# Group norm, 2:4 sparse 3x3 convolution, bias and residual add

A Trainium2 kernel in raw Bass, and a series of changes to it. Each change is traced through the code, then its result is given.

The kernel normalizes 16 images over groups of 4 channels, keeps the two largest magnitudes of each 4, convolves with likewise sparsified 3x3 weights and adds bias and input. Images go through in 7 row chunks, two images at a time in the halves of `xs`; the gpsimd queue loads and stores them and splits the weights, while the sync queue loads the channel-block layout and moves each mask through DRAM. The vector queue computes statistics, thresholds, masked values and the row combinations in the two rings of `v16`; the scalar queue computes magnitudes, fp16 high parts, part of the sums and the PSUM evacuation. The tensor queue transposes the weights once and then accumulates each chunk in two sets of four PSUM banks. A prologue prepares the first chunks, `slots` then runs chunk `t` while chunks up to `t + 12` are prepared, and semaphores with cumulative counts order the queues.

## The reference

~~~python
import numpy as np
import jax
import jax.numpy as jnp
def _softmax(x, axis=-1):
    return jax.nn.softmax(x, axis=axis)
def _gelu(x):
    return jax.nn.gelu(x, approximate=True)
def _silu(x):
    return jax.nn.silu(x)
def _sigmoid(x):
    return jax.nn.sigmoid(x)
def _layernorm(x, axis=-1, eps=1e-5):
    m = jnp.mean(x, axis=axis, keepdims=True)
    v = jnp.var(x, axis=axis, keepdims=True)
    return (x - m) / jnp.sqrt(v + eps)
def _scatter_add(tgt, idx, src, axis=0):
    return tgt.at[idx].add(src)
def _segment_sum(src, seg, n):
    return jax.ops.segment_sum(src, seg, n)
kernel_name = 'mk_conv_preact_d1_conv_nchw128_7919fc'
def setup_inputs(seed: int = 0):
    np.random.seed(seed)
    _w = jnp.asarray
    def _rec_inputs():
        import jax
        import jax.numpy as jnp
        _gk = jax.random.key(seed)
        x = -0.0002091 + 1 * jax.random.normal(jax.random.fold_in(_gk, 1), (16, 128, 112, 112), jnp.float32)
        return x
    x = _rec_inputs()
    def _L0_conv_setup():
        import jax, jax.numpy as jnp
        import numpy as np
        BLOCK = 4
        KEEP = 2
        def nm_sparsify_last(t, m=BLOCK, n=KEEP):
            shape = t.shape
            b = t.reshape(-1, m)
            a = jnp.abs(b)
            topv, _ = jax.lax.top_k(a, n)
            thr = topv[:, n - 1:n]
            keep = (a >= thr) & (a != 0.0)
            return jnp.where(keep, b, 0.0).reshape(shape)
        def sparsify_input(x):
            xc = jnp.transpose(x, (0, 2, 3, 1))
            xc = nm_sparsify_last(xc)
            return jnp.transpose(xc, (0, 3, 1, 2))
        def sparsify_weight(w):
            wc = jnp.transpose(w, (0, 2, 3, 1))
            wc = nm_sparsify_last(wc)
            return jnp.transpose(wc, (0, 3, 1, 2))
        key = jax.random.key(seed)
        k1, k2, k3 = jax.random.split(key, 3)
        x = jax.random.normal(k1, (16, 128, 112, 112), dtype=jnp.float32)
        weight = jax.random.normal(k2, (128, 128, 3, 3), dtype=jnp.float32) * 0.05
        bias_p = jax.random.normal(k3, (128,), dtype=jnp.float32)
        return {'x': x, 'weight': weight, 'bias_p': bias_p}
    _L0_conv_all = _L0_conv_setup()
    _L0_conv_in = {k: v for k, v in _L0_conv_all.items() if k in ('weight', 'bias_p', )}
    del _L0_conv_all
    return {
        "x": x,
        "L0_conv_weight": _L0_conv_in["weight"],
        "L0_conv_bias_p": _L0_conv_in["bias_p"],
    }
def reference(x, L0_conv_weight, L0_conv_bias_p):
    import jax
    import jax.numpy as jnp
    def _L0_conv_ref(x, weight, bias_p):
        import jax, jax.numpy as jnp
        import numpy as np
        BLOCK = 4
        KEEP = 2
        def nm_sparsify_last(t, m=BLOCK, n=KEEP):
            shape = t.shape
            b = t.reshape(-1, m)
            a = jnp.abs(b)
            topv, _ = jax.lax.top_k(a, n)
            thr = topv[:, n - 1:n]
            keep = (a >= thr) & (a != 0.0)
            return jnp.where(keep, b, 0.0).reshape(shape)
        def sparsify_input(x):
            xc = jnp.transpose(x, (0, 2, 3, 1))
            xc = nm_sparsify_last(xc)
            return jnp.transpose(xc, (0, 3, 1, 2))
        def sparsify_weight(w):
            wc = jnp.transpose(w, (0, 2, 3, 1))
            wc = nm_sparsify_last(wc)
            return jnp.transpose(wc, (0, 3, 1, 2))
        xs = sparsify_input(x)
        ws = sparsify_weight(weight)
        out = jax.lax.conv_general_dilated(xs, ws, window_strides=(1, 1), padding=((1, 1), (1, 1)), lhs_dilation=(1, 1), rhs_dilation=(1, 1), dimension_numbers=('NCHW', 'OIHW', 'NCHW'), feature_group_count=1)
        return out + bias_p[None, :, None, None]
    def _gn(v, G=32, eps=1e-5):
        B_, C_, H_, W_ = v.shape
        g = v.reshape(B_, G, C_ // G, H_, W_)
        m = jnp.mean(g, axis=(2, 3, 4), keepdims=True)
        s = jnp.var(g, axis=(2, 3, 4), keepdims=True)
        return ((g - m) / jnp.sqrt(s + eps)).reshape(v.shape)
    def _ln_c(v, eps=1e-6):
        m = jnp.mean(v, axis=1, keepdims=True)
        s = jnp.var(v, axis=1, keepdims=True)
        return (v - m) / jnp.sqrt(s + eps)
    def _ln_t(v, eps=1e-5):
        m = jnp.mean(v, axis=-1, keepdims=True)
        s = jnp.var(v, axis=-1, keepdims=True)
        return (v - m) / jnp.sqrt(s + eps)
    def _to_tokens(v):
        B_, C_, H_, W_ = v.shape
        return v.reshape(B_, C_, H_ * W_).transpose(0, 2, 1)
    def _from_tokens(t, like):
        B_, C_, H_, W_ = like.shape
        return t.transpose(0, 2, 1).reshape(B_, C_, H_, W_)
    x = x + _L0_conv_ref(_gn(x), L0_conv_weight, L0_conv_bias_p)
    return x
_drawn_inputs = setup_inputs
def setup_inputs(seed=0):
    import zlib
    import numpy as np
    out = dict(_drawn_inputs(seed))
    spreads = {}
    factors = {}
    for name, (base, spread) in spreads.items():
        noise = np.random.default_rng([zlib.crc32(name.encode()), seed]).standard_normal(out[name].shape)
        drawn = base * np.exp(spread * noise) if base else spread * noise
        out[name] = jnp.asarray(drawn.astype(out[name].dtype))
    for name, factor in factors.items():
        out[name] = (out[name] * factor).astype(out[name].dtype)
    return out
~~~

## The kernel

This version passes the check below.

~~~python
from contextlib import ExitStack
import numpy as np
import concourse.bass as bass
from concourse import mybir
ALU = mybir.AluOpType
ACT = mybir.ActivationFunctionType
F32 = mybir.dt.float32
F16 = mybir.dt.float16
U32 = mybir.dt.uint32
U8 = mybir.dt.uint8
P = 128
IMAGES, H, W = 16, 112, 112
PIX = H * W
BLOCK = 4
GROUPS = P // BLOCK
TAPS = 9
EPS = 1e-5
CHUNKS = 7
CROWS = H // CHUNKS
CPIX = CROWS * W
QUARTERS = P // GROUPS
QPIX = CPIX // QUARTERS
PAIRS = CROWS // 2
QUADS = 2
QROWS = CROWS // QUADS
QP = QROWS // 2
TPIX = QP * W
BN = 448
BNS = CPIX // BN
DVE_STATS, ACT_STATS = (0, 4, 6), (1, 2, 3, 5)
XSCALE = 128.0
WSCALE = 4096.0
TINY = 2.0 ** -100
MSCALE = 2.0 ** -13
def conv_kernel(nc, x, weight, bias, ident, inject, avg_chan, avg_block, out):
    x_chan = x.rearrange("b c h w -> b c (h w)")
    out_chan = out.rearrange("b c h w -> b c (h w)")
    x_block = x.rearrange("b (g j) h w -> b g j (h w)", j=BLOCK)
    w_rows = weight.rearrange("o c kh kw -> o (c kh kw)")
    bias_col = bias.rearrange("(p a) -> p a", a=1)
    with ExitStack() as ctx:
        def sb(name, shape, dt):
            return ctx.enter_context(nc.sbuf_tensor(name, shape, dt))
        def sem(name):
            return ctx.enter_context(nc.semaphore(name))
        xs = sb("xs", [P, 2, PIX], F32)
        x16 = sb("x16", [P, 2, H + 2, W], F16)
        v16 = sb("v16", [P, 2, 4, 2, PAIRS, W], F16)
        m16 = sb("m16", [P, 2, TPIX], F16)
        xb = sb("xb", [P, BLOCK, QPIX], F32)
        tmp = sb("tmp", [P, BLOCK, QPIX], F32)
        mask_b = sb("mask_b", [P, BLOCK, QPIX], U8)
        mask_c = sb("mask_c", [P, CPIX], U8)
        z = sb("z", [P, CPIX], F32)
        stage = sb("stage", [P, CROWS, W], F32)
        w_hi = sb("w_hi", [P, TAPS, P], F16)
        w_lo = sb("w_lo", [P, 2, 3, P], F16)
        w_sum = sb("w_sum", [P, 2, 2, 3, P], F16)
        ident_s = sb("ident_s", [P, P], F16)
        inject_s = sb("inject_s", [P, 2, P], F16)
        avg_c = sb("avg_c", [P, P], F32)
        avg_b = sb("avg_b", [P, P], F32)
        bias_s = sb("bias_s", [P, 1], F32)
        w_pow = sb("w_pow", [P, 4], F32)
        NBN = 2 * BNS * len(DVE_STATS)
        NACT = len(ACT_STATS)
        tuples = sb("tuples", [P, NBN + NACT, 3], F32)
        act_sums = sb("act_sums", [P, 2, NACT], F32)
        shift = sb("shift", [P, 1], F32)
        tuple_tmp = sb("tuple_tmp", [P, 2, NACT], F32)
        junk = sb("junk", [P, CPIX], F16)
        cstat = sb("cstat", [P, 2], F32)
        small = sb("small", [P, 6], F32)
        params = sb("params", [P, 2, 3], F32)
        banks = ctx.enter_context(nc.psum_tensor("banks", [P, 2, 4, 512], F32))
        w_trans = banks[:, :, :, :].rearrange("p a b n -> p (a b) n").bitcast(F16)
        mean_c_ps = banks[:, 1, 3, TPIX:TPIX + 1]
        mean_b_ps = banks[:, 1, 3, TPIX + 1:TPIX + 2]
        var_ps = banks[:, 0, 3, TPIX:TPIX + 1]
        weight_space = v16[:, :, :, :, :, :].rearrange("p r v n h w -> p (r v n h w)").bitcast(F32)
        WN = P * TAPS
        def weight_view(start, n):
            return weight_space[:, start * WN // 2:start * WN // 2 + n]
        wraw, wabs, wmask, wsp = (weight_view(n, WN) for n in (0, 2, 4, 6))
        wmin, wmax = weight_view(8, WN // 2), weight_view(9, WN // 2)
        whr, wlr = (weight_view(n, WN // 2).bitcast(F16) for n in (10, 11))
        wlo32, outer = weight_view(2, WN), weight_view(8, WN // 3)
        wsum = [[weight_view(4 + n, WN // 2)[:, m * WN // 6:(m + 1) * WN // 6].bitcast(F16) for m in range(2)]
                for n in range(2)]
        by_tap = [v.rearrange("o (c t) -> o t c", t=TAPS) for v in (whr, wlr)]
        by_col = [[wsum[n][m].rearrange("o (c k) -> o k c", k=3) for m in range(2)] for n in range(2)]
        turned = [
            (0, [by_tap[0][:, n, :] for n in range(5)], w_hi[:, 0:5, :]),
            (1, [by_tap[0][:, n, :] for n in range(5, TAPS)], w_hi[:, 5:TAPS, :]),
            (2, [by_tap[1][:, n, :] for n in (0, 1, 2, 6, 7, 8)], w_lo[:, :, :, :].rearrange("p a k o -> p (a k) o")),
            (4, [by_col[0][m][:, k, :] for m in range(2) for k in range(3)],
             w_sum[:, 0].rearrange("p m k o -> p (m k) o")),
            (5, [by_col[1][m][:, k, :] for m in range(2) for k in range(3)],
             w_sum[:, 1].rearrange("p m k o -> p (m k) o"))]
        first_blocks = [xb[:, :, :], stage[:, :, :].rearrange("p h w -> p (h w)").rearrange("p (j n) -> p j n", j=BLOCK),
                        xs[:, 1, PIX - CPIX:PIX].rearrange("p (j n) -> p j n", j=BLOCK), xb[:, :, :]]
        consts_in = sem("consts_in")
        x_loaded = [[sem(f"x_loaded{p}{k}") for k in range(CHUNKS)] for p in range(2)]
        stored = [[sem(f"stored{p}{k}") for k in range(CHUNKS)] for p in range(2)]
        xb_loaded = sem("xb_loaded")
        early_loaded = [sem("early_loaded1"), sem("early_loaded2")]
        zeroed = sem("zeroed")
        w_step = sem("w_step")
        w_abs_done = sem("w_abs_done")
        w_sparse = sem("w_sparse")
        w_split = sem("w_split")
        w_ready = sem("w_ready")
        w_turned = sem("w_turned")
        w_kept = sem("w_kept")
        w_in = sem("w_in")
        first_done = sem("first_done")
        bn_done = sem("bn_done")
        shift_kept = sem("shift_kept")
        act_summed = sem("act_summed")
        mean_part = sem("mean_part")
        square_part = sem("square_part")
        tuples_done = sem("tuples_done")
        counts_set = sem("counts_set")
        chan_stats = sem("chan_stats")
        group_mean = sem("group_mean")
        mean_kept = sem("mean_kept")
        negmean_kept = sem("negmean_kept")
        mean_off = sem("mean_off")
        chan_var = sem("chan_var")
        group_var = sem("group_var")
        var_eps = sem("var_eps")
        root = sem("root")
        inv_root = sem("inv_root")
        root_twice = sem("root_twice")
        inv_twice = sem("inv_twice")
        scale_kept = sem("scale_kept")
        abs_done = sem("abs_done")
        pair_min = sem("pair_min")
        pair_max = sem("pair_max")
        max_of_min = sem("max_of_min")
        min_of_max = sem("min_of_max")
        thr_done = sem("thr_done")
        mask_done = sem("mask_done")
        mask_out_done = sem("mask_out_done")
        mask_moved = sem("mask_moved")
        z_done = sem("z_done")
        hi_done = sem("hi_done")
        lo_done = sem("lo_done")
        v_done = sem("v_done")
        m_done = sem("m_done")
        m_kept = sem("m_kept")
        quad_done = sem("quad_done")
        set_free = sem("set_free")
        stage_free = sem("stage_free")
        mask_dram = nc.dram_tensor("mask_dram", (QUARTERS, P * QPIX), U8).ap()
        mask_out = mask_dram.rearrange("q (g n) -> (q g) n", g=GROUPS)
        mask_in = mask_dram.rearrange("q (p n) -> p q n", n=QPIX)
        block = ctx.enter_context(nc.Block())
        def slots(eng, slot):
            def image(i, p):
                b = 2 * i + p
                for s in range(CHUNKS):
                    slot(i, b, p, s, CHUNKS * b + s)
            with eng.Fori(0, IMAGES // 2 - 1) as i:
                image(i, 0)
                image(i, 1)
            image(IMAGES // 2 - 1, 0)
            image(IMAGES // 2 - 1, 1)
        def exists(c):
            return not isinstance(c, int) or c < IMAGES * CHUNKS
        def ahead(i, p, s, n):
            m = CHUNKS * p + s + n
            return i + m // (2 * CHUNKS), m // CHUNKS % 2, m % CHUNKS
        def pix(k):
            return slice(k * CPIX, (k + 1) * CPIX)
        def rows(part, k):
            return x16[:, part, 1 + k * CROWS:1 + (k + 1) * CROWS, :].rearrange("p h w -> p (h w)")
        @block.sync
        def _(sp):
            def load_block(b, k, dst, done):
                for q in range(QUARTERS):
                    px = slice(k * CPIX + q * QPIX, k * CPIX + (q + 1) * QPIX)
                    sp.dma_start(dst[GROUPS * q:GROUPS * (q + 1), :, :], x_block[b, :, :, px]).then_inc(done, 16)
            def move_mask(c, following):
                sp.wait_ge(mask_done, c + 1)
                sp.dma_start(mask_out, mask_b[:, :, :].rearrange("p j n -> p (j n)")).then_inc(mask_out_done, 16)
                if following is not None:
                    load_block(*following, xb[:, :, :], xb_loaded)
                sp.wait_ge(mask_out_done, 16 * (c + 1))
                if isinstance(c, int) and c == 1:
                    sp.wait_ge(z_done, 1)
                sp.dma_start(mask_c[:, :].rearrange("p (q n) -> p q n", q=QUARTERS), mask_in).then_inc(mask_moved, 16)
            sp.dma_start(wraw, w_rows).then_inc(w_in, 16)
            sp.dma_start(bias_s[:, :], bias_col).then_inc(consts_in, 16)
            sp.dma_start(ident_s[:, :], ident).then_inc(consts_in, 16)
            sp.dma_start(inject_s[:, :, :], inject).then_inc(consts_in, 16)
            sp.dma_start(avg_c[:, :], avg_chan).then_inc(consts_in, 16)
            sp.dma_start(avg_b[:, :], avg_block).then_inc(consts_in, 16)
            sp.wait_ge(x_loaded[0][CHUNKS - 3], 16)
            load_block(0, 0, first_blocks[0], xb_loaded)
            load_block(0, 1, first_blocks[1], early_loaded[0])
            load_block(0, 2, first_blocks[2], early_loaded[1])
            move_mask(0, None)
            load_block(0, 3, xb[:, :, :], xb_loaded)
            sp.wait_ge(mask_moved, 16)
            move_mask(1, None)
            move_mask(2, None)
            move_mask(3, (0, 4))
            def slot(i, b, p, s, t):
                if exists(t + 4):
                    fi, fp, fk = ahead(i, p, s, 5)
                    move_mask(t + 4, (2 * fi + fp, fk) if exists(t + 5) else None)
            slots(sp, slot)
        @block.gpsimd
        def _(pool):
            def tap_row(v, n):
                return v.rearrange("o (c r k) -> o c r k", r=3, k=3)[:, :, n, :]
            steps = [0]
            def step(ins, wait=True):
                steps[0] += 1
                ins.then_inc(w_split, 1)
                if wait:
                    pool.wait_ge(w_split, steps[0])
            G = nc.gpsimd
            def split_weights():
                pool.wait_ge(w_sparse, 1)
                step(G.tensor_scalar(wsp, wsp, w_pow[:, 2:3], WSCALE, ALU.mult, ALU.mult))
                step(G.tensor_copy(whr, wsp))
                step(G.tensor_tensor(wlo32, wsp, whr, ALU.subtract))
                step(G.tensor_copy(wlr, wlo32))
            def sum_weights():
                outer3 = outer.rearrange("o (c k) -> o c k", k=3)
                for n, w in enumerate((wsp, wlo32)):
                    step(G.tensor_tensor(outer3, tap_row(w, 0), tap_row(w, 2), ALU.add))
                    for m, op in enumerate((ALU.add, ALU.subtract)):
                        step(G.tensor_tensor(wsum[n][m].rearrange("o (c k) -> o c k", k=3), outer3, tap_row(w, 1), op),
                             wait=m == 1)
                pool.sem_inc(w_ready, 1)
            def second_image(*chunks):
                for k in chunks:
                    pool.dma_start(xs[:, 1, pix(k)], x_chan[1, :, pix(k)]).then_inc(x_loaded[1][k], 16)
            for k in range(CHUNKS):
                pool.dma_start(xs[:, 0, pix(k)], x_chan[0, :, pix(k)]).then_inc(x_loaded[0][k], 16)
            nc.gpsimd.memset(x16[:, :, 0, :], 0.0).then_inc(zeroed, 1)
            nc.gpsimd.memset(x16[:, :, H + 1, :], 0.0).then_inc(zeroed, 1)
            for n in range(NACT):
                nc.gpsimd.memset(tuples[:, NBN + n, 0:1], float(CPIX)).then_inc(counts_set, 1)
            split_weights()
            pool.wait_ge(early_loaded[1], 64)
            second_image(0, 1)
            sum_weights()
            pool.wait_ge(mask_moved, 16)
            second_image(2)
            pool.wait_ge(mask_moved, 32)
            second_image(3, 4)
            pool.wait_ge(mask_moved, 48)
            second_image(5, 6)
            def slot(i, b, p, s, t):
                pool.wait_ge(stage_free, t + 2)
                pool.dma_start(out_chan[b, :, pix(s)], xs[:, p, pix(s)]).then_inc(stored[p][s], 16)
                if exists(t + 2 * CHUNKS):
                    pool.wait_ge(stored[p][s], 16 * (i + 1))
                    pool.dma_start(xs[:, p, pix(s)], x_chan[b + 2, :, pix(s)]).then_inc(x_loaded[p][s], 16)
            slots(pool, slot)
            for p in range(2):
                for k in range(CHUNKS):
                    pool.wait_ge(stored[p][k], 16 * (IMAGES // 2))
        @block.scalar
        def _(act):
            def absolute(c, i, p, k, blk=xb[:, :, :]):
                if isinstance(c, int) and c in (1, 2):
                    act.wait_ge(early_loaded[c - 1], 64)
                elif isinstance(c, int) and c == 0:
                    act.wait_ge(xb_loaded, 64)
                else:
                    act.wait_ge(xb_loaded, 64 * (c - 1))
                if k == 0:
                    act.wait_ge(negmean_kept, 2 * i + p + 1)
                nc.scalar.activation(blk, blk, ACT.Abs, bias=params[:, p, 1:2], scale=1.0).then_inc(abs_done, 1)
            def high(c, i, p, k):
                act.wait_ge(z_done, c + 1)
                if k == 0:
                    act.wait_ge(scale_kept, 2 * i + p + 1)
                nc.scalar.activation(rows(0, k), z[:, :], ACT.Copy, scale=params[:, p, 2:3]).then_inc(hi_done, 1)
            def square_root(n):
                act.wait_ge(var_eps, n + 1)
                nc.scalar.activation(small[:, 3:4], small[:, 2:3], ACT.Sqrt).then_inc(root, 1)
            def keep_m(t, q):
                act.wait_ge(m_done, QUADS * t + q + 1)
                nc.scalar.activation(m16[:, :, :], banks[:, q, 2:4, 0:TPIX], ACT.Copy,
                                     scale=MSCALE).then_inc(m_kept, 1)
            def evacuate(t, q):
                act.wait_ge(quad_done, QUADS * t + q + 1)
                if q == 0:
                    act.wait_ge(stage_free, t + 1)
                dst = stage[:, q * QROWS:(q + 1) * QROWS, :].rearrange("p (r e) w -> p e r w", e=2)
                src = banks[:, q, 0:2, 0:TPIX].rearrange("p e (r w) -> p e r w", w=W)
                nc.scalar.activation(dst, src, ACT.Identity, bias=bias_s[:, 0:1],
                                     scale=w_pow[:, 3:4]).then_inc(set_free, 1)
            def sums(i, p, k, square):
                n = ACT_STATS.index(k)
                if not square:
                    act.wait_ge(x_loaded[p][k], 16 * (i + 1))
                    if n == 0:
                        act.wait_ge(shift_kept, 2 * i + p + 1)
                before = 2 * (NACT * (2 * i + p) + n) + int(square)
                if not isinstance(before, int) or before > 0:
                    act.wait_ge(act_summed, before)
                nc.scalar.activation(junk[:, :], xs[:, p, pix(k)], ACT.Square if square else ACT.Identity,
                                     bias=shift[:, 0:1], scale=1.0,
                                     accum_out=act_sums[:, int(square), n:n + 1]).then_inc(act_summed, 1)
            act.sem_inc(set_free, 2)
            act.wait_ge(w_in, 16)
            nc.scalar.activation(wabs, wraw, ACT.Abs).then_inc(w_abs_done, 1)
            for k in ACT_STATS:
                sums(0, 0, k, False)
                sums(0, 0, k, True)
            absolute(0, 0, 0, 0, first_blocks[0])
            square_root(0)
            absolute(1, 0, 0, 1, first_blocks[1])
            for n, (bank, srcs, dst) in enumerate(turned):
                act.wait_ge(w_turned, n + 1)
                src = w_trans[:, bank, 0:len(srcs) * P].rearrange("p (n o) -> p n o", o=P)
                nc.scalar.activation(dst, src, ACT.Copy).then_inc(w_kept, 1)
            absolute(2, 0, 0, 2, first_blocks[2])
            high(0, 0, 0, 0)
            sums(0, 1, 1, False)
            sums(0, 1, 1, True)
            absolute(3, 0, 0, 3, first_blocks[3])
            high(1, 0, 0, 1)
            for k in (2, 3):
                sums(0, 1, k, False)
                sums(0, 1, k, True)
            high(2, 0, 0, 2)
            act.wait_ge(consts_in, 80)
            def slot(i, b, p, s, t):
                stat = ahead(i, p, s, 12)
                summed = exists(t + 12) and stat[2] in ACT_STATS
                keep_m(t, 0)
                if exists(t + 4):
                    absolute(t + 4, *ahead(i, p, s, 4))
                evacuate(t, 0)
                if s == 2 and exists(t + CHUNKS):
                    square_root(b + 1)
                if summed:
                    sums(*stat, False)
                keep_m(t, 1)
                if exists(t + 3):
                    high(t + 3, *ahead(i, p, s, 3))
                if summed:
                    sums(*stat, True)
                evacuate(t, 1)
            slots(act, slot)
        @block.vector
        def _(dve):
            V = nc.vector
            def stats(i, p, k, parts=range(BNS)):
                if k not in DVE_STATS:
                    return
                dve.wait_ge(x_loaded[p][k], 16 * (i + 1))
                for m in parts:
                    px = k * CPIX + m * BN
                    at = 2 * (DVE_STATS.index(k) * BNS + m)
                    ins = V.bn_stats(out=tuples[:, at:at + 2, :].rearrange("p a b -> p (a b)"), in_=xs[:, p, px:px + BN])
                    if k == 0 and m == 0:
                        ins.then_inc(first_done, 1)
                        dve.wait_ge(first_done, 2 * i + p + 1)
                        V.tensor_scalar(shift[:, :], tuples[:, 0, 1:2], -1.0, None, ALU.mult).then_inc(shift_kept, 1)
                if m == BNS - 1:
                    ins.then_inc(bn_done, 1)
            def finish_tuples(n):
                dve.wait_ge(act_summed, 2 * NACT * (n + 1))
                V.tensor_scalar(tuple_tmp[:, 0, :], act_sums[:, 0, :], 1.0 / CPIX, None, ALU.mult).then_inc(mean_part, 1)
                dve.wait_ge(mean_part, n + 1)
                V.tensor_tensor(tuple_tmp[:, 1, :], act_sums[:, 0, :], tuple_tmp[:, 0, :], ALU.mult).then_inc(square_part, 1)
                V.tensor_scalar(tuples[:, NBN:, 1], tuple_tmp[:, 0, :], shift[:, 0:1], None, ALU.subtract).then_inc(tuples_done, 1)
                dve.wait_ge(square_part, n + 1)
                V.tensor_tensor(tuples[:, NBN:, 2], act_sums[:, 1, :], tuple_tmp[:, 1, :], ALU.subtract).then_inc(tuples_done, 1)
            def tuples_ready(n):
                dve.wait_ge(tuples_done, 2 * (n + 1))
                dve.wait_ge(bn_done, len(DVE_STATS) * (n + 1))
            def channel_stats():
                V.bn_aggr(out=cstat[:, :], in_=tuples[:, :, :].rearrange("p a b -> p (a b)")).then_inc(chan_stats, 1)
            def keep_means(n, p):
                dve.wait_ge(group_mean, n + 1)
                V.tensor_copy(params[:, p, 0:1], mean_c_ps).then_inc(mean_kept, 1)
                V.tensor_scalar(params[:, p, 1:2], mean_b_ps, -1.0, None, ALU.mult).then_inc(negmean_kept, 1)
                dve.wait_ge(mean_kept, n + 1)
                V.tensor_tensor(small[:, 0:1], cstat[:, 0:1], params[:, p, 0:1], ALU.subtract).then_inc(mean_off, 1)
                dve.wait_ge(mean_off, n + 1)
                V.scalar_tensor_tensor(out=small[:, 1:2], in0=small[:, 0:1], scalar=small[:, 0:1],
                                       in1=cstat[:, 1:2], op0=ALU.mult, op1=ALU.add).then_inc(chan_var, 1)
            def keep_var(n):
                dve.wait_ge(group_var, n + 1)
                V.tensor_scalar(small[:, 2:3], var_ps, EPS, None, ALU.add).then_inc(var_eps, 1)
            def keep_scale(n, p):
                dve.wait_ge(root, n + 1)
                V.reciprocal(small[:, 4:5], small[:, 3:4]).then_inc(inv_root, 1)
                dve.wait_ge(inv_root, n + 1)
                V.scalar_tensor_tensor(out=small[:, 5:6], in0=small[:, 2:3], scalar=small[:, 4:5],
                                       in1=small[:, 3:4], op0=ALU.mult, op1=ALU.add).then_inc(root_twice, 1)
                dve.wait_ge(root_twice, n + 1)
                V.reciprocal(small[:, 4:5], small[:, 5:6]).then_inc(inv_twice, 1)
                dve.wait_ge(inv_twice, n + 1)
                V.tensor_scalar(params[:, p, 2:3], small[:, 4:5], 2.0 * XSCALE, None, ALU.mult).then_inc(scale_kept, 1)
            def compare(c, blk=xb[:, :, :]):
                dve.wait_ge(abs_done, c + 1)
                if isinstance(c, int) and 1 <= c < 4:
                    dve.wait_ge(mask_done, c)
                V.tensor_tensor(tmp[:, 0:2, :], blk[:, 0:2, :], blk[:, 2:4, :], ALU.min).then_inc(pair_min, 1)
                V.tensor_tensor(tmp[:, 2:4, :], blk[:, 0:2, :], blk[:, 2:4, :], ALU.max).then_inc(pair_max, 1)
            def threshold(c, blk=xb[:, :, :]):
                dve.wait_ge(pair_min, c + 1)
                V.tensor_tensor(tmp[:, 0, :], tmp[:, 0, :], tmp[:, 1, :], ALU.max).then_inc(max_of_min, 1)
                dve.wait_ge(pair_max, c + 1)
                V.tensor_tensor(tmp[:, 2, :], tmp[:, 2, :], tmp[:, 3, :], ALU.min).then_inc(min_of_max, 1)
                dve.wait_ge(max_of_min, c + 1)
                dve.wait_ge(min_of_max, c + 1)
                V.tensor_tensor(tmp[:, 1, :], tmp[:, 0, :], tmp[:, 2, :], ALU.max).then_inc(thr_done, 1)
                dve.wait_ge(thr_done, c + 1)
                if isinstance(c, int) and c == 1:
                    dve.wait_ge(mask_out_done, 16)
                V.tensor_tensor(mask_b[:, :, :], blk, tmp[:, 1:2, :].to_broadcast([P, BLOCK, QPIX]),
                                ALU.is_ge).then_inc(mask_done, 1)
            def sparse(c, i, p, k):
                dve.wait_ge(mask_moved, 16 * (c + 1))
                if isinstance(c, int) and c == 1:
                    dve.wait_ge(lo_done, c)
                V.scalar_tensor_tensor(out=z[:, :], in0=xs[:, p, pix(k)], scalar=params[:, p, 0:1],
                                       in1=mask_c[:, :], op0=ALU.subtract, op1=ALU.mult).then_inc(z_done, 1)
            def low(c, i, p, k):
                dve.wait_ge(hi_done, c + 1)
                V.scalar_tensor_tensor(out=rows(1, k), in0=z[:, :], scalar=params[:, p, 2:3], in1=rows(0, k),
                                       op0=ALU.mult, op1=ALU.subtract).then_inc(lo_done, 1)
            def combine(c, i, p, k, lows):
                dve.wait_ge(lo_done, lows)
                ring = (p * CHUNKS + k) % 2
                d0, d1, d2, d3 = (x16[:, :, k * CROWS + n:k * CROWS + n + CROWS - 1:2, :] for n in range(4))
                V.tensor_tensor(v16[:, ring, 0], d0, d2, ALU.subtract)
                V.tensor_tensor(v16[:, ring, 1], d1, d2, ALU.add)
                V.tensor_tensor(v16[:, ring, 2], d2, d1, ALU.subtract)
                V.tensor_tensor(v16[:, ring, 3], d3, d1, ALU.subtract).then_inc(v_done, 1)
            def residual(t, k, p):
                dve.wait_ge(set_free, QUADS * (t + 1) + 2)
                V.tensor_tensor(xs[:, p, pix(k)], xs[:, p, pix(k)], stage[:, :, :].rearrange("p h w -> p (h w)"),
                                ALU.add).then_inc(stage_free, 1)
            dve.sem_inc(stage_free, 1)
            steps = [0]
            def step(ins, wait=True):
                steps[0] += 1
                ins.then_inc(w_step, 1)
                if wait:
                    dve.wait_ge(w_step, steps[0])
            def by_four(v):
                return v.rearrange("o (g j t) -> o g j t", j=BLOCK, t=TAPS)
            def by_two(v):
                return v.rearrange("o (g j t) -> o g j t", j=2, t=TAPS)
            w_thr, w_min = by_two(wmin)[:, :, 0, :], by_two(wmax)[:, :, 0, :]
            def sparse_weights():
                dve.wait_ge(w_abs_done, 1)
                step(V.tensor_tensor(by_two(wmin), by_four(wabs)[:, :, 0:2, :], by_four(wabs)[:, :, 2:4, :], ALU.min),
                     wait=False)
                step(V.tensor_tensor(by_two(wmax), by_four(wabs)[:, :, 0:2, :], by_four(wabs)[:, :, 2:4, :], ALU.max))
                step(V.tensor_tensor(w_thr, w_thr, by_two(wmin)[:, :, 1, :], ALU.max), wait=False)
                step(V.tensor_tensor(w_min, w_min, by_two(wmax)[:, :, 1, :], ALU.min))
                step(V.tensor_tensor(w_thr, w_thr, w_min, ALU.max))
                for j in range(BLOCK):
                    step(V.tensor_tensor(by_four(wmask)[:, :, j, :], by_four(wabs)[:, :, j, :], w_thr, ALU.is_ge),
                         wait=False)
                step(V.tensor_reduce(w_pow[:, 0:1], wabs, mybir.AxisListType.X, ALU.max))
                step(V.tensor_tensor(wsp, wraw, wmask, ALU.mult), wait=False)
                step(V.tensor_scalar(w_pow[:, 0:1], w_pow[:, 0:1], TINY, None, ALU.max))
                step(V.tensor_scalar(w_pow[:, 1:2].bitcast(U32), w_pow[:, 0:1].bitcast(U32), 0x7F800000, None,
                                     ALU.bitwise_and))
                step(V.reciprocal(w_pow[:, 2:3], w_pow[:, 1:2]), wait=False)
                step(V.tensor_scalar(w_pow[:, 3:4], w_pow[:, 1:2], 1.0 / (XSCALE * WSCALE), None, ALU.mult))
                dve.sem_inc(w_sparse, 1)
            stats(0, 0, 0)
            sparse_weights()
            stats(0, 0, 4)
            stats(0, 0, 6)
            dve.wait_ge(counts_set, NACT)
            finish_tuples(0)
            tuples_ready(0)
            channel_stats()
            keep_means(0, 0)
            keep_var(0)
            keep_scale(0, 0)
            for c in range(2):
                compare(c, first_blocks[c])
                threshold(c, first_blocks[c])
            sparse(0, 0, 0, 0)
            stats(0, 1, 0, (0,))
            compare(2, first_blocks[2])
            dve.wait_ge(zeroed, 2)
            low(0, 0, 0, 0)
            sparse(1, 0, 0, 1)
            threshold(2, first_blocks[2])
            low(1, 0, 0, 1)
            dve.wait_ge(w_turned, len(turned))
            combine(0, 0, 0, 0, 2)
            sparse(2, 0, 0, 2)
            compare(3, first_blocks[3])
            low(2, 0, 0, 2)
            combine(1, 0, 0, 1, 3)
            threshold(3, first_blocks[3])
            stats(0, 1, 0, range(1, BNS))
            stats(0, 1, 4)
            def slot(i, b, p, s, t):
                more = exists(t + CHUNKS)
                if exists(t + 3):
                    sparse(t + 3, *ahead(i, p, s, 3))
                if s == 2 and more:
                    keep_var(b + 1)
                if exists(t + 4):
                    compare(t + 4)
                    threshold(t + 4)
                if s == 2 and more:
                    keep_scale(b + 1, 1 - p)
                if exists(t + 12):
                    stats(*ahead(i, p, s, 12))
                if s == 1 and more:
                    finish_tuples(b + 1)
                    tuples_ready(b + 1)
                if exists(t + 3):
                    low(t + 3, *ahead(i, p, s, 3))
                if s == 1 and more:
                    channel_stats()
                if exists(t + 2):
                    dve.wait_ge(quad_done, QUADS * (t + 1))
                    combine(t + 2, *ahead(i, p, s, 2), t + 4 if exists(t + 3) else t + 3)
                if s == 1 and more:
                    keep_means(b + 1, 1 - p)
                residual(t, s, p)
            slots(dve, slot)
        @block.tensor
        def _(pe):
            def mean_products(n):
                pe.wait_ge(chan_stats, n + 1)
                nc.tensor.matmul(mean_c_ps, avg_c[:, :], cstat[:, 0:1], start=True, stop=True)
                nc.tensor.matmul(mean_b_ps, avg_b[:, :], cstat[:, 0:1], start=True, stop=True).then_inc(group_mean, 1)
            def var_product(n):
                pe.wait_ge(chan_var, n + 1)
                nc.tensor.matmul(var_ps, avg_c[:, :], small[:, 1:2], start=True, stop=True).then_inc(group_var, 1)
            def quad(t, p, s, q, between=None):
                r0 = s * CROWS + q * QROWS
                ring = (p * CHUNKS + s) % 2
                bank = [banks[:, q, n, 0:TPIX].rearrange("p (r w) -> p r w", w=W) for n in range(4)]
                def product(dst, w, src, dx, **flags):
                    u, v = max(0, -dx), min(W, W - dx)
                    return nc.tensor.matmul(dst[:, :, u:v], w, src[:, :, u + dx:v + dx], **flags)
                def correction(dst, kind, lo_w, hi_w, start, stop=False):
                    for dx in (0, -1, 1):
                        for part, w in ((0, lo_w), (1, hi_w)):
                            ins = product(dst, w(dx), v16[:, ring, kind, part, q * QP:(q + 1) * QP, :], dx,
                                          start=start and dx == 0 and part == 0,
                                          stop=stop and dx == 1 and part == 1)
                    return ins
                pe.wait_ge(set_free, QUADS * t + q + 1)
                for m in range(2):
                    ins = correction(bank[2 + m], 1 + m, lambda dx: w_sum[:, 1, m, dx + 1, :],
                                     lambda dx: w_sum[:, 0, m, dx + 1, :], True, True)
                ins.then_inc(m_done, 1)
                if between:
                    between()
                for odd in range(2):
                    for n, (dy, dx) in enumerate(sorted(((dy, dx) for dy in (-1, 0, 1) for dx in (-1, 0, 1)),
                                                        key=lambda d: d != (0, 0))):
                        r = 1 + r0 + odd + dy
                        product(bank[odd], w_hi[:, (dy + 1) * 3 + dx + 1, :], x16[:, 0, r:r + QROWS - 1:2, :], dx,
                                start=n == 0, stop=False)
                    correction(bank[odd], 3 * odd, lambda dx: w_lo[:, odd, dx + 1, :],
                               lambda dx: w_hi[:, 6 * odd + dx + 1, :], False)
                pe.wait_ge(m_kept, QUADS * t + q + 1)
                for odd in range(2):
                    for m in range(2):
                        ins = nc.tensor.matmul(banks[:, q, odd, 0:TPIX], inject_s[:, odd & m, :], m16[:, m, :],
                                               start=False, stop=m == 1)
                ins.then_inc(quad_done, 1)
            pe.wait_ge(consts_in, 80)
            mean_products(0)
            var_product(0)
            pe.wait_ge(w_ready, 1)
            for bank, srcs, dst in turned:
                for n, src in enumerate(srcs):
                    ins = nc.tensor.transpose(w_trans[:, bank, n * P:(n + 1) * P], src, ident_s[:, :])
                ins.then_inc(w_turned, 1)
            pe.wait_ge(w_kept, len(turned))
            pe.wait_ge(var_eps, 1)
            def slot(i, b, p, s, t):
                pe.wait_ge(v_done, t + 1)
                more = exists(t + CHUNKS)
                if s == 3 and more:
                    pe.wait_ge(var_eps, b + 2)
                if s == 2 and more:
                    quad(t, p, s, 0, between=lambda: mean_products(b + 1))
                    var_product(b + 1)
                else:
                    quad(t, p, s, 0)
                quad(t, p, s, 1)
            slots(pe, slot)
_OUT = (IMAGES, P, H, W)
def kernel(x, L0_conv_weight, L0_conv_bias_p):
    import concourse.bacc as bacc
    from concourse.bass_utils import run_bass_kernel_spmd
    nc = bacc.Bacc("TRN2", target_bir_lowering=False, num_devices=1, dynamic_dma_scratch_size=1024)
    chan, spot = np.arange(P), np.arange(P)
    eye = np.eye(P, dtype=np.float16)
    inject = eye * np.float16(0.5 / MSCALE)
    arrays = {
        "x": np.ascontiguousarray(x),
        "weight": np.ascontiguousarray(L0_conv_weight),
        "bias": np.ascontiguousarray(L0_conv_bias_p),
        "ident": eye,
        "inject": np.stack([inject, -inject], axis=1),
        "avg_chan": ((chan[:, None] // BLOCK == spot[None, :] // BLOCK) / BLOCK).astype(np.float32),
        "avg_block": ((chan[:, None] // BLOCK == spot[None, :] % GROUPS) / BLOCK).astype(np.float32),
    }
    args = [nc.dram_tensor(n, a.shape, mybir.dt.from_np(a.dtype), kind="ExternalInput").ap() for n, a in arrays.items()]
    out = nc.dram_tensor("out", _OUT, F32, kind="ExternalOutput").ap()
    conv_kernel(nc, *args, out)
    r = run_bass_kernel_spmd(nc, [arrays], core_ids=[0])
    return r.results[0]["out"]
~~~

## The check

Each version is built for the chip and then run in the instruction-level simulator with its race detector on. The run must end, and the outputs must be finite and agree with the reference within bounds. A version can fail by a data race (a PSUM bank conflict among them), a semaphore race, a deadlock, NaN or inf, wrong values, a read of memory that it has not written, or a refusal by the build. The simulator fills memory that was never written with NaN and refuses most reads of bytes that still belong to an earlier tile.

## Change 1, to the kernel above

~~~diff
--- before.py
+++ after.py
@@ -358,7 +358,7 @@
                 if k not in DVE_STATS:
                     return
                 dve.wait_ge(x_loaded[p][k], 16 * (i + 1))
-                for m in parts:
+                for m in range(BNS):
                     px = k * CPIX + m * BN
                     at = 2 * (DVE_STATS.index(k) * BNS + m)
                     ins = V.bn_stats(out=tuples[:, at:at + 2, :].rearrange("p a b -> p (a b)"), in_=xs[:, p, px:px + BN])
~~~

The change makes `stats` loop over all `BNS` sub-blocks on every call, so its `parts` argument no longer limits the two prologue calls for chunk 0 of image 1. Two things are to be checked: whether every write of `shift` is ordered against the `sums` that read it, and whether `first_done`, `shift_kept` and `bn_done` rise exactly as often per image as their waits count.

The vector queue calls `stats` for chunk 0 of image 1 twice: `stats(0, 1, 0, (0,))`, and after `threshold(3, first_blocks[3])` with `range(1, BNS)`. Under `for m in range(BNS):` both calls meet `k == 0 and m == 0`, so `shift` is written twice. The sums of chunk 5, in slot 0, have no wait on `shift_kept`, since `n == 0` holds for chunk 1 alone. The second write is unordered against the first of them.

`first_done` reaches 1 with image 0, 2 with the first call and 3 with the second, while both calls wait for `2 * i + p + 1`, which is 2. In the second call that wait is already met when `bn_stats` rewrites `tuples[:, 0:2, :]`, and `tensor_scalar` then reads `tuples[:, 0, 1:2]`. The Trainium skill (VectorE: DVE Perf Modes) states that the drain does not make a same-engine read after write safe.

This read of `tuples` is a race, met before the `shift` fault because the instruction reads before it writes. The rewritten bytes equal the old ones, so a chip would read the same mean here. `bn_done` also rises once too often.

Verdict: it fails with a data race.

Result: the version failed with a data race.

~~~text
RaceCondition: Single-core race (core 0)
READ(tuples) without proper synchronization with prior op WRITE(tuples) which is DVE instruction #86, but this READ is only synchronized with DVE instructions through #84.
Prior Instruction I-1764 : DVE BNStats wait:S[x_loaded10]>=16 out=[dt.float32@tuples_set:[[84, 128], [1, 6]]] in=[dt.float32@xs_set+12544:[[25088, 128], [1, 448]]]  update:S[first_done]++1
Current Instruction I-1766 : DVE TensorScalarPtr wait:S[first_done]>=2 out=[dt.float32@shift_set:[[1, 128], [1, 1]]] in=[dt.float32@tuples_set+1:[[84, 128], [1, 1]], -1] op0=AluOpType.mult reverse0=False op1=AluOpType.bypass reverse1=False apply_transpose=False is_tensor_scalar_addr=False is_scalar_tensor_tensor=False is_tensor_tensor_scan=False negate_second_output=False  update:S[shift_kept]++1
  F
~~~

## Change 2, to the kernel above

~~~diff
--- before.py
+++ after.py
@@ -113,7 +113,6 @@
         w_turned = sem("w_turned")
         w_kept = sem("w_kept")
         w_in = sem("w_in")
-        first_done = sem("first_done")
         bn_done = sem("bn_done")
         shift_kept = sem("shift_kept")
         act_summed = sem("act_summed")
@@ -200,8 +199,7 @@
             load_block(0, 0, first_blocks[0], xb_loaded)
             load_block(0, 1, first_blocks[1], early_loaded[0])
             load_block(0, 2, first_blocks[2], early_loaded[1])
-            move_mask(0, None)
-            load_block(0, 3, xb[:, :, :], xb_loaded)
+            move_mask(0, (0, 3))
             sp.wait_ge(mask_moved, 16)
             move_mask(1, None)
             move_mask(2, None)
@@ -221,24 +219,20 @@
                 ins.then_inc(w_split, 1)
                 if wait:
                     pool.wait_ge(w_split, steps[0])
-            G = nc.gpsimd
             def split_weights():
+                G = nc.gpsimd
+                outer3 = outer.rearrange("o (c k) -> o c k", k=3)
                 pool.wait_ge(w_sparse, 1)
                 step(G.tensor_scalar(wsp, wsp, w_pow[:, 2:3], WSCALE, ALU.mult, ALU.mult))
                 step(G.tensor_copy(whr, wsp))
                 step(G.tensor_tensor(wlo32, wsp, whr, ALU.subtract))
-                step(G.tensor_copy(wlr, wlo32))
-            def sum_weights():
-                outer3 = outer.rearrange("o (c k) -> o c k", k=3)
+                step(G.tensor_copy(wlr, wlo32), wait=False)
                 for n, w in enumerate((wsp, wlo32)):
                     step(G.tensor_tensor(outer3, tap_row(w, 0), tap_row(w, 2), ALU.add))
                     for m, op in enumerate((ALU.add, ALU.subtract)):
                         step(G.tensor_tensor(wsum[n][m].rearrange("o (c k) -> o c k", k=3), outer3, tap_row(w, 1), op),
                              wait=m == 1)
                 pool.sem_inc(w_ready, 1)
-            def second_image(*chunks):
-                for k in chunks:
-                    pool.dma_start(xs[:, 1, pix(k)], x_chan[1, :, pix(k)]).then_inc(x_loaded[1][k], 16)
             for k in range(CHUNKS):
                 pool.dma_start(xs[:, 0, pix(k)], x_chan[0, :, pix(k)]).then_inc(x_loaded[0][k], 16)
             nc.gpsimd.memset(x16[:, :, 0, :], 0.0).then_inc(zeroed, 1)
@@ -246,15 +240,12 @@
             for n in range(NACT):
                 nc.gpsimd.memset(tuples[:, NBN + n, 0:1], float(CPIX)).then_inc(counts_set, 1)
             split_weights()
-            pool.wait_ge(early_loaded[1], 64)
-            second_image(0, 1)
-            sum_weights()
-            pool.wait_ge(mask_moved, 16)
-            second_image(2)
-            pool.wait_ge(mask_moved, 32)
-            second_image(3, 4)
-            pool.wait_ge(mask_moved, 48)
-            second_image(5, 6)
+            pool.wait_ge(w_turned, len(turned))
+            for masks, chunks in ((0, (0,)), (1, (4, 1)), (2, (2, 3)), (3, (5, 6))):
+                if masks:
+                    pool.wait_ge(mask_moved, 16 * masks)
+                for k in chunks:
+                    pool.dma_start(xs[:, 1, pix(k)], x_chan[1, :, pix(k)]).then_inc(x_loaded[1][k], 16)
             def slot(i, b, p, s, t):
                 pool.wait_ge(stage_free, t + 2)
                 pool.dma_start(out_chan[b, :, pix(s)], xs[:, p, pix(s)]).then_inc(stored[p][s], 16)
@@ -324,14 +315,13 @@
                 nc.scalar.activation(dst, src, ACT.Copy).then_inc(w_kept, 1)
             absolute(2, 0, 0, 2, first_blocks[2])
             high(0, 0, 0, 0)
-            sums(0, 1, 1, False)
-            sums(0, 1, 1, True)
+            high(1, 0, 0, 1)
             absolute(3, 0, 0, 3, first_blocks[3])
-            high(1, 0, 0, 1)
-            for k in (2, 3):
-                sums(0, 1, k, False)
-                sums(0, 1, k, True)
             high(2, 0, 0, 2)
+            for k in ACT_STATS:
+                if k < 12 - CHUNKS:
+                    sums(0, 1, k, False)
+                    sums(0, 1, k, True)
             act.wait_ge(consts_in, 80)
             def slot(i, b, p, s, t):
                 stat = ahead(i, p, s, 12)
@@ -354,20 +344,18 @@
         @block.vector
         def _(dve):
             V = nc.vector
-            def stats(i, p, k, parts=range(BNS)):
+            def stats(i, p, k):
                 if k not in DVE_STATS:
                     return
                 dve.wait_ge(x_loaded[p][k], 16 * (i + 1))
-                for m in parts:
+                for m in range(BNS):
                     px = k * CPIX + m * BN
                     at = 2 * (DVE_STATS.index(k) * BNS + m)
                     ins = V.bn_stats(out=tuples[:, at:at + 2, :].rearrange("p a b -> p (a b)"), in_=xs[:, p, px:px + BN])
-                    if k == 0 and m == 0:
-                        ins.then_inc(first_done, 1)
-                        dve.wait_ge(first_done, 2 * i + p + 1)
-                        V.tensor_scalar(shift[:, :], tuples[:, 0, 1:2], -1.0, None, ALU.mult).then_inc(shift_kept, 1)
-                if m == BNS - 1:
-                    ins.then_inc(bn_done, 1)
+                ins.then_inc(bn_done, 1)
+                if k == 0:
+                    dve.wait_ge(bn_done, len(DVE_STATS) * (2 * i + p) + 1)
+                    V.tensor_scalar(shift[:, :], tuples[:, 0, 1:2], -1.0, None, ALU.mult).then_inc(shift_kept, 1)
             def finish_tuples(n):
                 dve.wait_ge(act_summed, 2 * NACT * (n + 1))
                 V.tensor_scalar(tuple_tmp[:, 0, :], act_sums[:, 0, :], 1.0 / CPIX, None, ALU.mult).then_inc(mean_part, 1)
@@ -490,22 +478,20 @@
                 compare(c, first_blocks[c])
                 threshold(c, first_blocks[c])
             sparse(0, 0, 0, 0)
-            stats(0, 1, 0, (0,))
-            compare(2, first_blocks[2])
+            stats(0, 1, 0)
             dve.wait_ge(zeroed, 2)
             low(0, 0, 0, 0)
             sparse(1, 0, 0, 1)
+            compare(2, first_blocks[2])
+            low(1, 0, 0, 1)
+            combine(0, 0, 0, 0, 2)
             threshold(2, first_blocks[2])
-            low(1, 0, 0, 1)
-            dve.wait_ge(w_turned, len(turned))
-            combine(0, 0, 0, 0, 2)
+            compare(3, first_blocks[3])
             sparse(2, 0, 0, 2)
-            compare(3, first_blocks[3])
+            stats(0, 1, 4)
             low(2, 0, 0, 2)
             combine(1, 0, 0, 1, 3)
             threshold(3, first_blocks[3])
-            stats(0, 1, 0, range(1, BNS))
-            stats(0, 1, 4)
             def slot(i, b, p, s, t):
                 more = exists(t + CHUNKS)
                 if exists(t + 3):
~~~

The change reorders the prologue on every queue but the tensor queue, loads image 1 after `w_turned`, drops the vector queue's own `w_turned` wait and replaces `first_done` by `bn_done`. Two things are to be checked: whether `combine(0, ...)` writes `v16` only after the transposes have read the weight views there, and whether the reordered waits of `sparse`, `high`, `absolute`, `stats` and `sums` form no cycle.

The last transpose of each of the 5 groups raises `w_turned`, and the Trainium skill (TensorE: Matmul & The Clock Gate) has matmuls complete in program order. The scalar queue passes `act.wait_ge(w_turned, n + 1)` up to 5 before it issues `high(0, 0, 0, 0)`. `combine(0, 0, 0, 0, 2)` waits for `lo_done` 2, hence for `low(0, 0, 0, 0)`, hence for `hi_done` 1. The gpsimd accesses end before `w_ready`, which the transposes await. Every read of the views precedes the first `v16` write.

`stats(0, 1, 0)` needs chunk 0, held last by `w_turned`, whose transposes need work issued before `compare(0, ...)`. `sparse(1, ...)` needs `threshold(1, ...)`, `z_done` 1 and, through `low(0, ...)` and `high(0, ...)`, `lo_done` 1, all earlier. `high(1, ...)` needs `z_done` 2. `absolute(3, ...)` needs block 3, released by `mask_done` 1, and serves `compare(3, ...)`. `sparse(2, ...)` needs the earlier `threshold(2, ...)`; `stats(0, 1, 4)` needs `mask_moved` 16. `high(2, ...)` needs `z_done` 3, and the `sums` stand behind it. No wait points at work behind itself, and `bn_done` is 3 per image, so chunk 0 makes it `len(DVE_STATS) * (2 * i + p) + 1`.

Verdict: it passes the check.

Result: the version passed the check.

## Change 3, on top of change 2

~~~diff
--- before.py
+++ after.py
@@ -77,16 +77,18 @@
         mean_c_ps = banks[:, 1, 3, TPIX:TPIX + 1]
         mean_b_ps = banks[:, 1, 3, TPIX + 1:TPIX + 2]
         var_ps = banks[:, 0, 3, TPIX:TPIX + 1]
-        weight_space = v16[:, :, :, :, :, :].rearrange("p r v n h w -> p (r v n h w)").bitcast(F32)
+        at = [0]
+        def weight_space(n, dt=F32):
+            words = n if dt == F32 else n // 2
+            at[0] += words
+            view = xs[:, 1, at[0] - words:at[0]]
+            return view if dt == F32 else view.bitcast(dt)
         WN = P * TAPS
-        def weight_view(start, n):
-            return weight_space[:, start * WN // 2:start * WN // 2 + n]
-        wraw, wabs, wmask, wsp = (weight_view(n, WN) for n in (0, 2, 4, 6))
-        wmin, wmax = weight_view(8, WN // 2), weight_view(9, WN // 2)
-        whr, wlr = (weight_view(n, WN // 2).bitcast(F16) for n in (10, 11))
-        wlo32, outer = weight_view(2, WN), weight_view(8, WN // 3)
-        wsum = [[weight_view(4 + n, WN // 2)[:, m * WN // 6:(m + 1) * WN // 6].bitcast(F16) for m in range(2)]
-                for n in range(2)]
+        wraw, wabs, wmask, wsp, wlo32 = (weight_space(WN) for _ in range(5))
+        wmin, wmax = weight_space(WN // 2), weight_space(WN // 2)
+        whr, wlr = weight_space(WN, F16), weight_space(WN, F16)
+        outer = weight_space(WN // 3)
+        wsum = [[weight_space(WN // 3, F16) for _ in range(2)] for _ in range(2)]
         by_tap = [v.rearrange("o (c t) -> o t c", t=TAPS) for v in (whr, wlr)]
         by_col = [[wsum[n][m].rearrange("o (c k) -> o k c", k=3) for m in range(2)] for n in range(2)]
         turned = [
~~~

The change moves the weight scratch views from `v16` into `xs[:, 1, :]`, laid out one after another without reuse. Two things are to be checked: whether every access to these views ends before image 1's chunks are loaded over them, and whether the views end below the last chunk of `xs[:, 1]`, which `first_blocks[2]` occupies.

The views are touched in a chain. The sync load of `wraw` raises `w_in`; the scalar queue then writes `wabs` and raises `w_abs_done`; `sparse_weights` waits for that, and its final `step` waits for all its increments before `dve.sem_inc(w_sparse, 1)`. The gpsimd `split_weights` follows `w_sparse`; its unwaited `wlr` copy is counted in the `w_split` totals that later steps await, before `pool.sem_inc(w_ready, 1)`. The transposes await `w_ready` and raise `w_turned` to 5. In the version it starts from, `pool.wait_ge(w_turned, len(turned))` stands ahead of every load of image 1. All accesses are over when chunk 0 is requested.

In words of `xs[:, 1, :]`, with `WN` 1152: five F32 views end at 5760, `wmin` and `wmax` at 6912, `whr` and `wlr` (576 words each) at 8064, `outer` (384) at 8448 and four `wsum` views (192 each) at 9216. `first_blocks[2]` starts at `PIX - CPIX`, 12544 - 1792 = 10752. The block and the views share no word, and the load of chunk 6 over that block waits for `mask_moved` 48, behind `threshold(2, ...)`.

Verdict: it passes the check.

Result: the version passed the check.

## Change 4, on top of change 3

~~~diff
--- before.py
+++ after.py
@@ -324,16 +324,15 @@
                 if k < 12 - CHUNKS:
                     sums(0, 1, k, False)
                     sums(0, 1, k, True)
+            absolute(4, 0, 0, 4)
             act.wait_ge(consts_in, 80)
             def slot(i, b, p, s, t):
                 stat = ahead(i, p, s, 12)
                 summed = exists(t + 12) and stat[2] in ACT_STATS
+                if s == 3 and exists(t + CHUNKS):
+                    square_root(b + 1)
                 keep_m(t, 0)
-                if exists(t + 4):
-                    absolute(t + 4, *ahead(i, p, s, 4))
                 evacuate(t, 0)
-                if s == 2 and exists(t + CHUNKS):
-                    square_root(b + 1)
                 if summed:
                     sums(*stat, False)
                 keep_m(t, 1)
@@ -342,6 +341,8 @@
                 if summed:
                     sums(*stat, True)
                 evacuate(t, 1)
+                if exists(t + 5):
+                    absolute(t + 5, *ahead(i, p, s, 5))
             slots(act, slot)
         @block.vector
         def _(dve):
~~~

The change issues `absolute` one chunk earlier, at the end of the preceding slot, and moves `square_root(b + 1)` from slot `s == 2` to the start of `s == 3`. Two things are to be checked: whether the scalar queue reaches `square_root` without work the vector queue issues after `keep_scale` waits on `root`, and whether `absolute(t + 5)` rewrites `xb` only after `threshold(t + 4)` has read it.

In slot `s == 2` the vector queue issues `sparse(t + 3, ...)`, `keep_var(b + 1)`, `compare(t + 4)` and `threshold(t + 4)`, then `keep_scale` waits on `root`. To reach `square_root(b + 1)` the scalar queue must end its own slot `s == 2`. Both evacuations need the quads of `t`, whose `v_done` came from slot `t - 2`, and `stage_free` `t + 1` from `residual` in slot `t - 1`. No `sums` run, as chunk (2 + 12) % 7 = 0 is not in `ACT_STATS`. `high(t + 3, ...)` is chunk 5 and needs only `z_done` `t + 4`. `absolute(t + 5)` is chunk 0 of the next image; `negmean_kept` `b + 2` came in slot `s == 1`, and its block load follows `threshold(t + 4)`. All of this precedes `keep_scale`.

`absolute(t + 5)` waits for `64 * (c - 1)`, 64(t + 4) increments of `xb_loaded`: blocks 0 and 3 to `t + 5` at 64 each. That last load is issued in `move_mask(t + 4, ...)` after `mask_done` `t + 5`, raised by the `is_ge` of `threshold(t + 4)`, the last reader of `xb`. The prologue's `absolute(4, 0, 0, 4)` likewise follows `threshold(3, ...)` through 192.

Verdict: it passes the check.

Result: the version passed the check.

## Change 5, to the kernel above

~~~diff
--- before.py
+++ after.py
@@ -77,16 +77,18 @@
         mean_c_ps = banks[:, 1, 3, TPIX:TPIX + 1]
         mean_b_ps = banks[:, 1, 3, TPIX + 1:TPIX + 2]
         var_ps = banks[:, 0, 3, TPIX:TPIX + 1]
-        weight_space = v16[:, :, :, :, :, :].rearrange("p r v n h w -> p (r v n h w)").bitcast(F32)
+        at = [0]
+        def weight_space(n, dt=F32):
+            words = n if dt == F32 else n // 2
+            at[0] += words
+            view = xs[:, 1, at[0] - words:at[0]]
+            return view if dt == F32 else view.bitcast(dt)
         WN = P * TAPS
-        def weight_view(start, n):
-            return weight_space[:, start * WN // 2:start * WN // 2 + n]
-        wraw, wabs, wmask, wsp = (weight_view(n, WN) for n in (0, 2, 4, 6))
-        wmin, wmax = weight_view(8, WN // 2), weight_view(9, WN // 2)
-        whr, wlr = (weight_view(n, WN // 2).bitcast(F16) for n in (10, 11))
-        wlo32, outer = weight_view(2, WN), weight_view(8, WN // 3)
-        wsum = [[weight_view(4 + n, WN // 2)[:, m * WN // 6:(m + 1) * WN // 6].bitcast(F16) for m in range(2)]
-                for n in range(2)]
+        wraw, wabs, wmask, wsp, wlo32 = (weight_space(WN) for _ in range(5))
+        wmin, wmax = weight_space(WN // 2), weight_space(WN // 2)
+        whr, wlr = weight_space(WN, F16), weight_space(WN, F16)
+        outer = weight_space(WN // 3)
+        wsum = [[weight_space(WN // 3, F16) for _ in range(2)] for _ in range(2)]
         by_tap = [v.rearrange("o (c t) -> o t c", t=TAPS) for v in (whr, wlr)]
         by_col = [[wsum[n][m].rearrange("o (c k) -> o k c", k=3) for m in range(2)] for n in range(2)]
         turned = [
~~~

The change moves the weight scratch views from `v16` to consecutive words of `xs[:, 1, :]`, leaving the order of `second_image` and `sum_weights` as it was. Two things are to be checked: whether `second_image(0, 1)` leaves intact the `wsp` words that `sum_weights` reads, and whether the transposes have read `whr`, `wlr` and `wsum` before `second_image(3, 4)` lands.

In words of `xs[:, 1, :]`, with `WN` 1152, `wraw` takes 0 to 1151, `wabs` to 2303, `wmask` to 3455 and `wsp` 3456 to 4607. Chunk 1 is `pix(1)`, words 1792 to 3583, so it covers the first 128 words of `wsp`. The gpsimd queue issues `second_image(0, 1)` ahead of `sum_weights()`, whose first step adds `tap_row(wsp, 0)` and `tap_row(wsp, 2)`, reading from word 3456 on. Between the two calls nothing waits on `x_loaded[1][1]`, and a landed chunk leaves image values where the weights were. The load's write and this read are a race on `xs`, and the sums could be wrong on a chip too.

`whr` begins at word 6912, `wlr` at 7488 and `wsum` spans 8448 to 9215; chunks 3 and 4 cover 5376 to 8959. They are requested after `mask_moved` 32, which follows `threshold(1, ...)` and `z_done` 1, both ahead of `dve.wait_ge(w_turned, len(turned))`. No wait holds these loads for the transposes, which is a second fault. It is met later, because the loads are issued after `sum_weights()` on the same queue.

Verdict: it fails with a data race.

Result: the version failed with a data race.

~~~text
RaceCondition: Single-core race (core 0)
READ(xs) without proper synchronization with prior op WRITE(xs) that updates x_loaded11 to 16, but this READ only waited on x_loaded11 >= 0. The prior op is SDMA packets on SWDGE queue 0 (qPoolDynamic) engines 0,1,2,3,4,5,6,7,8,9,10,11,12,13,14,15 (#8 on engine 0).
Prior Instruction I-612 :  PL DMACopy out=[dt.float32@xs_set+14336:[[25088, 128], [1, 1792]]] in=[dt.float32@x_set+1607424:[[12544, 128], [1, 1792]]] queue=qPoolDynamic mode=Copy oob_is_err=True cce_op=AluOpType.bypass single_packet=False ant_dge_precooked=False  update:S[x_loaded11]+=16
[cut]
~~~
